# Attention megakernel: channel-interleaved layout for the q, k, o weights and the output, regrouped start-up loads, and second-half probability splitting in pairs

A Trainium2 kernel in raw Bass, reviewed for correctness before it was run.

## The reference

~~~python
import numpy as np
import jax
import jax.numpy as jnp
def _softmax(x, axis=-1):
    return jax.nn.softmax(x, axis=axis)
def _gelu(x):
    return jax.nn.gelu(x, approximate=True)
def _silu(x):
    return jax.nn.silu(x)
def _sigmoid(x):
    return jax.nn.sigmoid(x)
def _layernorm(x, axis=-1, eps=1e-5):
    m = jnp.mean(x, axis=axis, keepdims=True)
    v = jnp.var(x, axis=axis, keepdims=True)
    return (x - m) / jnp.sqrt(v + eps)
def _scatter_add(tgt, idx, src, axis=0):
    return tgt.at[idx].add(src)
def _segment_sum(src, seg, n):
    return jax.ops.segment_sum(src, seg, n)
kernel_name = 'mk_conv_seq_d1_conv_nchw512_364b45'
def setup_inputs(seed: int = 0):
    np.random.seed(seed)
    _w = jnp.asarray
    def _rec_inputs():
        import jax
        import jax.numpy as jnp
        _gk = jax.random.key(seed)
        x = 7.22e-05 + 1 * jax.random.normal(jax.random.fold_in(_gk, 1), (16, 512, 32, 32), jnp.float32)
        return x
    x = _rec_inputs()
    def _L0_conv_setup():
        import jax, jax.numpy as jnp
        import numpy as np
        NUM_GROUPS = 32
        EPS = 1e-06
        def group_norm(x, gamma, beta):
            B, C, H, W = x.shape
            xg = x.reshape(B, NUM_GROUPS, C // NUM_GROUPS, H, W)
            mean = jnp.mean(xg, axis=(2, 3, 4), keepdims=True)
            var = jnp.var(xg, axis=(2, 3, 4), keepdims=True)
            xn = ((xg - mean) * jax.lax.rsqrt(var + EPS)).reshape(B, C, H, W)
            return xn * gamma[None, :, None, None] + beta[None, :, None, None]
        def conv1x1(x, w, b):
            return jnp.einsum('oc,bchw->bohw', w, x) + b[None, :, None, None]
        key = jax.random.key(seed)
        ks = jax.random.split(key, 10)
        B, C, H, W = (16, 512, 32, 32)
        s = 1.0 / np.sqrt(C)
        inp = {'hidden_states': jax.random.normal(ks[0], (B, C, H, W), dtype=jnp.float32), 'norm_gamma': jnp.ones((C,), dtype=jnp.float32), 'norm_beta': jnp.zeros((C,), dtype=jnp.float32), 'wq': jax.random.normal(ks[1], (C, C), dtype=jnp.float32) * s, 'bq': jnp.zeros((C,), dtype=jnp.float32), 'wk': jax.random.normal(ks[2], (C, C), dtype=jnp.float32) * s, 'bk': jnp.zeros((C,), dtype=jnp.float32), 'wv': jax.random.normal(ks[3], (C, C), dtype=jnp.float32) * s, 'bv': jnp.zeros((C,), dtype=jnp.float32), 'wo': jax.random.normal(ks[4], (C, C), dtype=jnp.float32) * s, 'bo': jnp.zeros((C,), dtype=jnp.float32)}
        return inp
    _L0_conv_all = _L0_conv_setup()
    _L0_conv_in = {k: v for k, v in _L0_conv_all.items() if k in ('norm_gamma', 'norm_beta', 'wq', 'bq', 'wk', 'bk', 'wv', 'bv', 'wo', 'bo', )}
    del _L0_conv_all
    return {
        "x": x,
        "L0_conv_norm_gamma": _L0_conv_in["norm_gamma"],
        "L0_conv_norm_beta": _L0_conv_in["norm_beta"],
        "L0_conv_wq": _L0_conv_in["wq"],
        "L0_conv_bq": _L0_conv_in["bq"],
        "L0_conv_wk": _L0_conv_in["wk"],
        "L0_conv_bk": _L0_conv_in["bk"],
        "L0_conv_wv": _L0_conv_in["wv"],
        "L0_conv_bv": _L0_conv_in["bv"],
        "L0_conv_wo": _L0_conv_in["wo"],
        "L0_conv_bo": _L0_conv_in["bo"],
    }
def reference(x, L0_conv_norm_gamma, L0_conv_norm_beta, L0_conv_wq, L0_conv_bq, L0_conv_wk, L0_conv_bk, L0_conv_wv, L0_conv_bv, L0_conv_wo, L0_conv_bo):
    import jax
    import jax.numpy as jnp
    def _L0_conv_ref(hidden_states, norm_gamma, norm_beta, wq, bq, wk, bk, wv, bv, wo, bo):
        import jax, jax.numpy as jnp
        import numpy as np
        NUM_GROUPS = 32
        EPS = 1e-06
        def group_norm(x, gamma, beta):
            B, C, H, W = x.shape
            xg = x.reshape(B, NUM_GROUPS, C // NUM_GROUPS, H, W)
            mean = jnp.mean(xg, axis=(2, 3, 4), keepdims=True)
            var = jnp.var(xg, axis=(2, 3, 4), keepdims=True)
            xn = ((xg - mean) * jax.lax.rsqrt(var + EPS)).reshape(B, C, H, W)
            return xn * gamma[None, :, None, None] + beta[None, :, None, None]
        def conv1x1(x, w, b):
            return jnp.einsum('oc,bchw->bohw', w, x) + b[None, :, None, None]
        residual = hidden_states
        h = group_norm(hidden_states, norm_gamma, norm_beta)
        q = conv1x1(h, wq, bq)
        k = conv1x1(h, wk, bk)
        v = conv1x1(h, wv, bv)
        B, C, H, W = q.shape
        N = H * W
        qf = q.reshape(B, C, N)
        kf = k.reshape(B, C, N)
        vf = v.reshape(B, C, N)
        scale = float(C) ** (-0.5)
        attn = jnp.einsum('bci,bcj->bij', qf, kf) * scale
        attn = jax.nn.softmax(attn, axis=2)
        out = jnp.einsum('bcj,bij->bci', vf, attn).reshape(B, C, H, W)
        out = conv1x1(out, wo, bo)
        return residual + out
    def _gn(v, G=32, eps=1e-5):
        B_, C_, H_, W_ = v.shape
        g = v.reshape(B_, G, C_ // G, H_, W_)
        m = jnp.mean(g, axis=(2, 3, 4), keepdims=True)
        s = jnp.var(g, axis=(2, 3, 4), keepdims=True)
        return ((g - m) / jnp.sqrt(s + eps)).reshape(v.shape)
    def _ln_c(v, eps=1e-6):
        m = jnp.mean(v, axis=1, keepdims=True)
        s = jnp.var(v, axis=1, keepdims=True)
        return (v - m) / jnp.sqrt(s + eps)
    def _ln_t(v, eps=1e-5):
        m = jnp.mean(v, axis=-1, keepdims=True)
        s = jnp.var(v, axis=-1, keepdims=True)
        return (v - m) / jnp.sqrt(s + eps)
    def _to_tokens(v):
        B_, C_, H_, W_ = v.shape
        return v.reshape(B_, C_, H_ * W_).transpose(0, 2, 1)
    def _from_tokens(t, like):
        B_, C_, H_, W_ = like.shape
        return t.transpose(0, 2, 1).reshape(B_, C_, H_, W_)
    x = _L0_conv_ref(x, L0_conv_norm_gamma, L0_conv_norm_beta, L0_conv_wq, L0_conv_bq, L0_conv_wk, L0_conv_bk, L0_conv_wv, L0_conv_bv, L0_conv_wo, L0_conv_bo)
    return x
_drawn_inputs = setup_inputs
def setup_inputs(seed=0):
    import zlib
    import numpy as np
    out = dict(_drawn_inputs(seed))
    spreads = {'L0_conv_norm_gamma': (1.0, 0.2),
     'L0_conv_norm_beta': (0.0, 0.1),
     'L0_conv_bq': (0.0, 0.8),
     'L0_conv_bk': (0.0, 0.8),
     'L0_conv_bv': (0.0, 0.1),
     'L0_conv_bo': (0.0, 0.1)}
    factors = {}
    for name, (base, spread) in spreads.items():
        noise = np.random.default_rng([zlib.crc32(name.encode()), seed]).standard_normal(out[name].shape)
        drawn = base * np.exp(spread * noise) if base else spread * noise
        out[name] = jnp.asarray(drawn.astype(out[name].dtype))
    for name, factor in factors.items():
        out[name] = (out[name] * factor).astype(out[name].dtype)
    return out
~~~

## The kernel before

This version passed the check below.

Parts that the change does not touch are left out, as marked.

~~~python
from contextlib import ExitStack
import concourse.bass as bass
from concourse import mybir
F32 = mybir.dt.float32
F32R = mybir.dt.float32r
ALU = mybir.AluOpType
ACT = mybir.ActivationFunctionType
MAX_ALL = bass.bass_isa.ReduceOp.max
ADD_ALL = bass.bass_isa.ReduceOp.add
AX = mybir.AxisListType
P = 128
GROUPS = 32
EPS = 1e-6
A11, A12, A22, S1, S2, S3, S4 = range(7)
OF_H = {1: A11, 2: A12, 3: S4, 4: A22, 5: S1, 6: S2, 7: S3}
OF_T = {2: 0, 3: 1, 1: 2, 4: 3, 6: 4, 5: 5, 7: 6}
T_ORDER = (4, 5, 2, 7, 6, 1, 3)
T_AT = {p: n + 1 for n, p in enumerate(T_ORDER)}
W_ORDER = (2, 1, 3, 4, 5, 7, 6)
W_AT = {p: n + 1 for n, p in enumerate(W_ORDER)}
H_ORDER = (A22, A12, A11, S1, S3, S2, S4)
H_AT = {x: n + 1 for n, x in enumerate(H_ORDER)}
H_FIRST = (A22, S1, A12, S3, S2, A11, S4)
H_FIRST_AT = {x: n + 1 for n, x in enumerate(H_FIRST)}
H_FIRST_HIGH = (A22, A12, S1, S3, A11, S2, S4)
H_FIRST_HIGH_AT = {x: n + 1 for n, x in enumerate(H_FIRST_HIGH)}
S_ORDER = tuple((7, q) for q in range(4)) + tuple(
    (p, q) for pair in ((0, 1), (2, 3)) for p in (1, 6, 5, 3, 2, 4) for q in pair)
S_AT = {pq: n + 1 for n, pq in enumerate(S_ORDER)}
C_ORDER = ("D3", "D1", "D2", "B11", "B22", "B21")
C_AT = {x: n + 1 for n, x in enumerate(C_ORDER)}
PRODUCT_OF = {"D3": 7, "D1": 5, "D2": 6, "B11": 1, "B22": 3, "D4": 4, "B21": 2}
L_ORDER = ("D3", "D4", "B11", "D2", "D1", "B22", "B21")
L_AT = {PRODUCT_OF[x]: n + 1 for n, x in enumerate(L_ORDER)}
G_ORDER = ("D3", "D1", "D2", "D4", "B11", "B22", "B21")
G_AT = {PRODUCT_OF[x]: n + 1 for n, x in enumerate(G_ORDER)}
V_ORDER = tuple((p, q) for p in (7, 1, 6, 5, 3, 4, 2) for q in range(4))
V_AT = {pq: n + 1 for n, pq in enumerate(V_ORDER)}
VA_ORDER = tuple((x, r) for x in ("C22", "C21", "C11") for r in range(2))
VA_AT = {xr: n + 1 for n, xr in enumerate(VA_ORDER)}
VG_ORDER = (("C22", 0), ("C12", 0), ("C12", 1), ("C22", 1), ("C21", 0), ("C21", 1), ("C11", 0), ("C11", 1))
VG_AT = {xr: n + 1 for n, xr in enumerate(VG_ORDER)}
VL_ORDER = (("C12", 0), ("C22", 0), ("C12", 1), ("C21", 0), ("C22", 1), ("C21", 1), ("C11", 0), ("C11", 1))
VL_AT = {xr: n + 1 for n, xr in enumerate(VL_ORDER)}
J_ORDER = (4, 5, 6, 7, 0, 1, 2, 3)
G_PAIRS = (2, 3, 0, 1)
ADD_ORDER = tuple((x, q) for pair in ((0, 1), (2, 3)) for x in ("C22", "C11", "C21") for q in pair)
ADD_AT = {xq: n + 1 for n, xq in enumerate(ADD_ORDER)}
def attention_program(nc, x, gamma, beta, wq, bq, wk, wv, bv, wo, bo, out):
    B, C, H, W = x.shape
    N = H * W
    KC = C // P
    NJ = N // P
    HALF = N // 2
    QUARTER = C // 2
    CG = C // GROUPS
    SCALE = float(C) ** -0.5
    PIECES = N * KC // HALF
    BLOCK = 32
    assert HALF == 512 and C == 512 and NJ == 2 * KC and P % CG == 0 and B >= 2
    x_d = x.rearrange("b (k p) h w -> b p k (h w)", p=P)
    out_d = out.rearrange("b (k p) h w -> b k p (h w)", p=P)
    w_d = {n: a.rearrange("(k p) n -> p k n", p=P) for n, a in (("q", wq), ("k", wk), ("v", wv), ("o", wo))}
    bq_d, *vec_d = [a.rearrange("(k p) -> p k", p=P) for a in (bq, gamma, beta, bo)]
    TW = 7 * 2 * QUARTER
    kept_t = nc.dram_tensor("kept_t", [P, 2, TW], F32).ap()
    kept_v = nc.dram_tensor("kept_v", [P, 2, TW], F32).ap()
    with ExitStack() as ctx:
        def sb(name, shape, dt=F32):
            return ctx.enter_context(nc.sbuf_tensor(name, [P, *shape], dt))
        def sem(name):
            return ctx.enter_context(nc.semaphore(name))
# ... lines 73 to 119 left out
        psum = ctx.enter_context(nc.psum_tensor("psum", [P, 8, 512], F32))
# ... lines 121 to 140 left out
        def v_block(a, x, r):
            rows = slice((KC if x in ("C21", "C22") else 0) + 2 * r, (KC if x in ("C21", "C22") else 0) + 2 * r + 2)
            return a[:, rows, slice(QUARTER, C) if x in ("C12", "C22") else slice(0, QUARTER)]
        def o_bank(n):
            return bank[n]
        bq_in, vec_in, bv_in = sem("bq_in"), sem("vec_in"), sem("bv_in")
        wo_in = [sem(f"wo_in{o}") for o in range(KC)]
        wv_in = [sem(f"wv_in{o}") for o in range(KC)]
        wk_in = [sem(f"wk_in{o}") for o in range(KC)]
        wq_in = [sem(f"wq_in{o}") for o in range(KC)]
        x0_in = [sem(f"x0_in{k}") for k in range(KC)]
        piece_in = [sem(f"piece_in{n}") for n in range(6)]
        full_in = [sem(f"full_in{k}") for k in range(KC)]
        kept_t_out, kept_v_out, wt_in, wvs_in = (sem(n) for n in ("kept_t_out", "kept_v_out", "wt_in", "wvs_in"))
        rest_in = sem("rest_in")
        out_stored = [sem(f"out_stored{n}") for n in range(8)]
# ... lines 157 to 187 left out
            return b * per_image + step
        def t_count(b, first, per_row, r, step):
            return 2 * (step - 1) + r + 1 if first else count(b, 2 * per_row, per_row * r + step)
        MAX_STEPS, SUM_STEPS = 7, 6
        @block.sync
        def _(sp):
            for o in range(KC):
                sp.dma_start(wk_raw[:, o, :], w_d["k"][:, o, :]).then_inc(wk_in[o], 16)
                sp.dma_start(wq_raw[:, o, :], w_d["q"][:, o, :]).then_inc(wq_in[o], 16)
            sp.dma_start(bq_s[:], bq_d, allow_slow_non_contiguous=True).then_inc(bq_in, 16)
            for k in (2, 3, 0, 1):
                sp.dma_start(full[:, k, :], x_d[0][:, k, :]).then_inc(x0_in[k], 16)
            for o in range(KC):
                sp.dma_start(wo_raw[:, o, :], w_d["o"][:, o, :]).then_inc(wo_in[o], 16)
            for n, a in enumerate(vec_d):
                sp.dma_start(vecs[:, n, :], a, allow_slow_non_contiguous=True).then_inc(vec_in, 16)
            for o in range(KC):
                sp.dma_start(wv_raw[:, o, :], w_d["v"][:, o, :]).then_inc(wv_in[o], 16)
            sp.wait_ge(wv_split, KC)
            sp.dma_start(bv_rows, bv.partition_broadcast(P)).then_inc(bv_in, 16)
            sp.wait_ge(wt_split, 7)
            sp.dma_start(kept_t, w_split[:].bitcast(F32)).then_inc(kept_t_out, 16)
            def image(b, more, first=False):
                sp.dma_start(out_d[b], x_d[b].rearrange("p k n -> k p n")).then_inc(rest_in, 16)
                def piece(n):
                    k, half = divmod(n, 2)
                    sp.dma_start(pieces[n % 6],
                                 x_d[b + 1][:, k, half * HALF:(half + 1) * HALF]).then_inc(piece_in[n % 6], 16)
                if more and not first:
                    sp.wait_ge(h_split, count(b, 7, 7))
# ... lines 218 to 229 left out
                if more:
# ... lines 231 to 236 left out
                    for k, x in ((3, None), (2, "C22"), (1, "C21"), (0, "C11")):
                        if x:
                            sp.wait_ge(v_split, count(b, 8, VL_AT[x, 1]))
                        sp.dma_start(full[:, k, :], x_d[b + 1][:, k, :]).then_inc(full_in[k], 16)
                    sp.wait_ge(v_summed, count(b, 28, 28))
                    if first:
                        sp.wait_ge(kept_v_out, 16)
                    sp.dma_start(w_split[:].bitcast(F32), kept_t).then_inc(wt_in, 16)
                else:
                    sp.wait_ge(h_split, count(b, 7, 7))
                    sp.dma_start(rest, x_d[b][:, KC - 1, HALF:N]).then_inc(rest_held, 16)
                    sp.wait_ge(rest_in, count(b, 16, 16))
                    sp.wait_ge(last_added, 1)
                    sp.dma_start(out_d[b, KC - 1, :, HALF:N], scaled(2 * KC - 1)).then_inc(last_stored, 16)
            image(0, True, True)
            with sp.Fori(1, B - 1) as b:
                image(b, True)
# ... lines 254 to 258 left out
        def _(pool):
# ... lines 260 to 265 left out
            def low_wv(o):
                pool.wait_ge(wv_high, o + 1)
                nc.gpsimd.tensor_tensor(wvs_lo[:, o, :], wv_raw[:, o, :], wvs_hi[:, o, :].bitcast(F32),
                                        ALU.subtract).then_inc(wv_split, 1)
            def deviation(b):
                pool.wait_ge(var_set, count(b, 1, 1))
# ... lines 272 to 278 left out
            deviation(0)
            pool.wait_ge(vec_in, 16 * len(vec_d))
            pool.wait_ge(rstd_set, 1)
            nc.gpsimd.tensor_tensor(h_scale[:], gamma_s, rstd[:], ALU.mult).then_inc(scale_step, 1)
            pool.wait_ge(scale_step, 1)
            nc.gpsimd.tensor_tensor(mean_scaled[:], chan_g_kv[:, :, 0], h_scale[:], ALU.mult).then_inc(scale_step, 1)
            pool.wait_ge(scale_step, 2)
            nc.gpsimd.tensor_tensor(h_shift[:], beta_s, mean_scaled[:], ALU.subtract).then_inc(scale_step, 1)
            for o in range(KC):
                low_wv(o)
            prime()
            def image(b, more):
                for half in range(2):
                    pool.wait_ge(max_step, count(b, MAX_STEPS, MAX_STEPS))
# ... lines 293 to 299 left out
                for half in range(2):
# ... lines 301 to 303 left out
                    nc.gpsimd.partition_all_reduce(wide[:, half, :], red[:, half, :], P, ADD_ALL).then_inc(sum_all, 1)
                pool.wait_ge(rest_in, count(b, 16, 16))
                for n in range(2 * KC if more else 2 * KC - 1):
                    half, c = divmod(n, KC)
# ... lines 308 to 312 left out
        def _(pe):
            def product(o, a_hi, a_lo, b_hi, b_lo, start, stop):
                nc.tensor.matmul(o, a_hi, b_hi, start=start, stop=False, skip_group_check=True)
                nc.tensor.matmul(o, a_hi, b_lo, start=False, stop=False, skip_group_check=True)
                return nc.tensor.matmul(o, a_lo, b_hi, start=False, stop=stop, skip_group_check=True)
            def cols(n):
                return slice(n * P, (n + 1) * P)
            pe.wait_ge(filler_set, 1)
            for _ in range(12):
                nc.tensor.matmul(bank[7], h_hi[:, 0, 0, 0:P], h_hi[:, 0, 0, :], start=True, stop=True,
                                 skip_group_check=True)
            for o in range(KC):
                pe.wait_ge(wk_split, o + 1)
                pe.wait_ge(wq_split, o + 1)
                for c in range(KC):
                    mm = product(bank[c], wq_hi[:, o, cols(c)], wq_lo[:, o, cols(c)],
                                 wk_hi[:, o, :], wk_lo[:, o, :], o == 0, o == KC - 1)
                    if o == KC - 1:
                        mm.then_inc(wkq_summed, 1)
            pe.wait_ge(consts_set, 4)
            for c in range(KC):
                pe.wait_ge(wo_in[c], 16)
            for n in range(KC):
                for c in range(KC):
                    mm = nc.tensor.transpose(bank[KC + n][:, cols(c)], wo_raw[:, c, cols(n)], ident[:])
                mm.then_inc(wo_turned, 1)
            pe.wait_ge(wot_split, 1)
            pe.wait_ge(bias_step, 2)
# ... lines 341 to 436 left out
            def v_product(q, p):
                at = (alpha_v if p in (1, 6, 5, 3) else gamma_v)[q // 2] + q % 2
                for k in range(2):
                    mm = product(bank[at][:, 0:QUARTER], h_hi[:, OF_H[p], k, cols(q)], h_lo[:, OF_H[p], k, cols(q)],
                                 wt_hi[:, p - 1, k, :], wt_lo[:, p - 1, k, :],
                                 k == 0 and p in (7, 1, 2), k == 1 and p in (3, 4, 2))
                mm.then_inc(v_summed, 1)
            def make_v(b, first=False):
                if first:
# ... lines 446 to 463 left out
            def outputs_0(b):
                for n, j in enumerate(J_ORDER):
                    if n == 0:
                        pe.wait_ge(v_split, count(b, 8, max(VL_AT["C12", 1], VL_AT["C21", 0], VL_AT["C22", 0])))
                    elif n == 2:
                        pe.wait_ge(v_split, count(b, 8, max(VL_AT["C21", 1], VL_AT["C22", 1])))
                    elif n in (4, 6):
                        pe.wait_ge(v_split, count(b, 8, VL_AT["C11", n // 2 - 2]))
                    pe.wait_ge(p_split, count(b, 16, n + 1))
                    for c in range(KC):
                        mm = product(o_bank(c)[:], v_hi[:, j, cols(c)], v_lo[:, j, cols(c)],
                                     p_hi[:, j, :], p_lo[:, j, :], n == 0, n == NJ - 1)
                        if n == NJ - 1:
                            mm.then_inc(o_summed, 1)
                    if n < NJ - 1:
                        mm.then_inc(p_used, 1)
            def outputs_1(b):
                for c in range(KC):
                    for n, j in enumerate(J_ORDER):
                        if c == 0:
                            pe.wait_ge(p_split, count(b, 16, NJ + n + 1))
                        mm = product(o_bank(KC + c)[:], v_hi[:, j, cols(c)], v_lo[:, j, cols(c)],
                                     p_hi[:, j, :], p_lo[:, j, :], n == 0, n == NJ - 1)
                    mm.then_inc(o_summed, 1)
            def image(b, more, first=False):
                if first:
                    make_first_t()
# ... lines 491 to 500 left out
                image(b, True)
            image(B - 1, False)
        @block.scalar
        def _(act):
            nc.scalar.preload_act_table(ACT.Exp)
            for o in range(KC):
                act.wait_ge(wk_in[o], 16)
                nc.scalar.copy(wk_hi[:, o, :], wk_raw[:, o, :]).then_inc(wk_high, 1)
                act.wait_ge(wq_in[o], 16)
                nc.scalar.copy(wq_hi[:, o, :], wq_raw[:, o, :]).then_inc(wq_high, 1)
            def normalise(b, k):
                act.wait_ge(scale_step, count(b, 3, 3))
                nc.scalar.activation(full[:, k, :], full[:, k, :], ACT.Identity, bias=h_shift[:, k:k + 1],
                                     scale=h_scale[:, k:k + 1]).then_inc(h_full, 1)
            def high_h(b, n, first=False):
                a = (H_FIRST if first else H_ORDER)[n]
                if a in (A11, A12, A22):
                    act.wait_ge(h_full, 2 if first and a == A22 else count(b, KC, KC))
                else:
                    act.wait_ge(h_summed, count(b, 4, {S1: 1, S3: 2, S2: 3, S4: 4}[a]))
                nc.scalar.copy(h_hi[:, a, :, :], (first_blocks if first else blocks)[a]).then_inc(h_high, 1)
            def high_wt(p):
                if p in (4, 5, 6, 7):
# ... lines 524 to 526 left out
                nc.scalar.activation(wt_hi[:, p - 1, :, :], wt_from[p], ACT.Identity,
                                     scale=-1.0 if p == 2 else 1.0).then_inc(wt_high, 1)
            act.wait_ge(bq_in, 16)
            for o in range(KC):
                nc.scalar.activation(bias_terms[o], wk_raw[:, o, :], ACT.Identity,
                                     scale=bq_s[:, o:o + 1]).then_inc(terms_set, 1)
            act.wait_ge(wkq_summed, 2)
            act.wait_ge(bias_step, 1)
            nc.scalar.copy(b12_copy, b12).then_inc(b12_copied, 1)
            for o in range(KC):
                act.wait_ge(wo_turned, o + 1)
                nc.scalar.copy(wot_hi[:, o, :], bank[KC + o]).then_inc(wot_high, 1)
            for o in range(KC):
                act.wait_ge(wv_in[o], 16)
                nc.scalar.copy(wvs_hi[:, o, :], wv_raw[:, o, :]).then_inc(wv_high, 1)
                if o == 0:
                    act.wait_ge(bias_summed, 1)
                    nc.scalar.copy(t_bias[:], bank[KC][:, 0:KC]).then_inc(t_bias_set, 1)
            for k in (2, 3):
                normalise(0, k)
# ... lines 547 to 552 left out
            def copy_wov(k):
                act.wait_ge(wov_summed, KC)
                if k > 1:
                    act.wait_ge(h_split, 7)
                nc.scalar.copy(wov[k // 2][:, k % 2, :], bank[KC + k]).then_inc(wov_copied, 1)
            def high_wv(n):
                p = W_ORDER[n]
# ... lines 560 to 563 left out
                if p in (4, 5, 6, 7):
                    act.wait_ge(wdv_set, {5: 1, 6: 2, 7: 3, 4: 4}[p])
                nc.scalar.copy(wt_hi[:, p - 1, :, :], wv_from[p]).then_inc(wvs_high, 1)
            def snap(b, r, n, name, at, first=False):
                act.wait_ge(t_summed, t_count(b, first, 7, r, at))
                if r == 1 and not first:
                    act.wait_ge(t_added, count(b, 12, C_AT[{"a": "D3", "b": "D2", "y": "D1"}[name]]))
                elif r == 1:
                    act.wait_ge(h_summed, 2)
                    act.wait_ge(h_split, 1)
                nc.scalar.copy(t_snap(first, r, name), bank[alpha_t[r]][:]).then_inc(t_snapped, 1)
            def high_t(b, r, name, first=False):
                p = PRODUCT_OF[name]
                if name == "D4":
                    act.wait_ge(t_summed, t_count(b, first, 7, r, T_AT[3]))
                    nc.scalar.copy(t_hi[:, OF_T[p], r, :], bank[alpha_t[r]][:]).then_inc(t_high, 1)
                else:
                    act.wait_ge(t_added, t_count(b, first, 6, r, C_AT[name]))
                    nc.scalar.copy(t_hi[:, OF_T[p], r, :], t_sum(first, r, name)).then_inc(t_high, 1)
            def snap_v(b, n, r):
                act.wait_ge(v_summed, count(b, 28, V_AT[(1, 6, 5)[n], 2 * r + 1]))
                act.wait_ge(s_added, count(b, 12, 12))
                nc.scalar.copy(v_snap(n, r), v_pair(alpha_v[r])).then_inc(v_snapped, 1)
            def high_v(b, x, r):
                if x == "C12":
                    act.wait_ge(v_summed, count(b, 28, V_AT[3, 2 * r + 1]))
                    of = v_pair(alpha_v[r])
                else:
                    act.wait_ge(v_added, count(b, 6, VA_AT[x, r]))
                    of = v_snap(v_sums[x], r)
                nc.scalar.copy(v_block(v_hi, x, r), of).then_inc(v_high, 1)
            def exponentials(b, half, n):
                j = half * NJ + 2 * G_PAIRS[n]
                act.wait_ge(centred, count(b, 8, half * 4 + n + 1))
                nc.scalar.activation(scores[:, j:j + 2, :], scores[:, j:j + 2, :], ACT.Exp,
                                     scale=SCALE).then_inc(exp_set, 1)
            def high_p(b, half, n):
                j = J_ORDER[n]
                act.wait_ge(exp_set, count(b, 8, half * 4 + n // 2 + 1))
                if half == 1 and n < NJ - 1:
                    act.wait_ge(p_used, count(b, NJ - 1, n + 1))
                elif half == 1:
                    act.wait_ge(o_summed, count(b, 8, KC))
                nc.scalar.copy(p_hi[:, j, :], scores[:, half * NJ + j, :]).then_inc(p_high, 1)
            def bias_output(b, n, last=False):
                c = n % KC
                act.wait_ge(o_scaled, count(b, 8, (0 if last else 8) + n + 1))
                nc.scalar.activation(scaled(n), scaled(n), ACT.Identity,
                                     bias=out_bias[:, c:c + 1]).then_inc(o_done, 1)
            def first_parts():
# ... lines 614 to 655 left out
            def image(b, more, first=False):
# ... lines 657 to 664 left out
                for pair in range(2):
                    for n, p in enumerate((1, 6, 5)):
                        for q in (2 * pair, 2 * pair + 1):
                            act.wait_ge(s_summed, count(b, 28, S_AT[p, q]))
                            if pair == 1:
                                act.wait_ge(s_added, count(b, 12, ADD_AT[("C11", "C21", "C22")[n], q - 2]))
                            nc.scalar.copy(snap_s(q, n), bank[alpha_s[q % 2]][:]).then_inc(s_snapped, 1)
                    for q in (2 * pair, 2 * pair + 1):
                        act.wait_ge(s_summed, count(b, 28, S_AT[3, q]))
                        act.wait_ge(t_split, count(b, 14, 14))
                        nc.scalar.copy(scores[:, NJ + q, :], bank[alpha_s[q % 2]][:]).then_inc(c12_copied, 1)
                    if first and pair == 0:
                        for n in range(3, 7):
# ... lines 678 to 684 left out
                exponentials(b, 0, 1)
                snap_v(b, 2, 1)
                high_v(b, "C22", 0)
                high_v(b, "C12", 0)
                exponentials(b, 0, 2)
                high_v(b, "C12", 1)
                high_p(b, 0, 0)
                high_p(b, 0, 1)
                high_v(b, "C22", 1)
                high_v(b, "C21", 0)
                exponentials(b, 0, 3)
                high_p(b, 0, 2)
                high_v(b, "C21", 1)
                high_p(b, 0, 3)
                high_v(b, "C11", 0)
                high_p(b, 0, 4)
                high_v(b, "C11", 1)
                for n in range(5, NJ):
                    high_p(b, 0, n)
                def next_full(k):
                    act.wait_ge(full_in[k], count(b, 16, 16))
                    normalise(b + 1, k)
                for n in range(4):
                    if more and n:
                        next_full(4 - n)
                    exponentials(b, 1, n)
                for n in range(NJ):
                    high_p(b, 1, n)
                    if more and n == 2:
                        next_full(0)
                    if more and 3 <= n < 6:
                        act.wait_ge(v_summed, count(b, 28, 28))
                        high_h(b + 1, n - 3)
                if more:
                    for n in range(3, 7):
                        high_h(b + 1, n)
                if first:
                    act.wait_ge(biases_set, 2)
                for n in range(KC):
# ... lines 724 to 732 left out
        def _(dve):
# ... lines 734 to 756 left out
            def group_variance(b):
# ... lines 758 to 760 left out
                nc.vector.tensor_tensor(diff[:], chan_kv[:, :, 0], chan_g_kv[:, :, 0],
                                        ALU.subtract).then_inc(group_step, 1)
                dve.wait_ge(group_step, count(b, 10, 5))
                nc.vector.tensor_tensor(square[:, 0:KC], diff[:], diff[:], ALU.mult).then_inc(group_step, 1)
# ... lines 765 to 769 left out
            def affine(b):
# ... lines 771 to 775 left out
                dve.wait_ge(scale_step, count(b, 3, 2))
                nc.vector.tensor_tensor(h_shift[:], beta_s, mean_scaled[:], ALU.subtract).then_inc(scale_step, 1)
            def sum_h(b, n, first=False):
                blocks_ = first_blocks if first else blocks
# ... lines 780 to 782 left out
                elif n == 1:
                    nc.vector.tensor_tensor(blocks[S3], blocks[A11], a21, ALU.subtract).then_inc(h_summed, 1)
                elif n == 2:
                    dve.wait_ge(h_summed, count(b, 4, 1))
                    nc.vector.tensor_tensor(blocks[S2], blocks[S1], blocks[A11], ALU.subtract).then_inc(h_summed, 1)
                else:
                    dve.wait_ge(h_summed, count(b, 4, 3))
                    nc.vector.tensor_tensor(blocks_[S4], blocks[A12], blocks[S2], ALU.subtract).then_inc(h_summed, 1)
            def low_h(b, n, first=False):
                a = (H_FIRST if first else H_ORDER)[n]
# ... lines 793 to 795 left out
                nc.vector.tensor_tensor(h_lo[:, a, :, :], (first_blocks if first else blocks)[a], h_hi[:, a, :, :].bitcast(F32),
                                        ALU.subtract).then_inc(h_split, 1)
            nc.vector.memset(h_hi[:, 0, 0, :].bitcast(F32), 0.0).then_inc(filler_set, 1)
            nc.vector.memset(chan[:], 0.0).then_inc(zeros_set, 1)
            nc.vector.memset(square[:], 0.0).then_inc(zeros_set, 1)
            for o in range(KC):
                dve.wait_ge(wk_high, o + 1)
                nc.vector.tensor_tensor(wk_lo[:, o, :], wk_raw[:, o, :], wk_hi[:, o, :].bitcast(F32),
                                        ALU.subtract).then_inc(wk_split, 1)
                dve.wait_ge(wq_high, o + 1)
                nc.vector.tensor_tensor(wq_lo[:, o, :], wq_raw[:, o, :], wq_hi[:, o, :].bitcast(F32),
                                        ALU.subtract).then_inc(wq_split, 1)
            for n in (4, 5, 6, 7, 0, 1, 2, 3):
                dve.wait_ge(x0_in[n // 2], 16)
# ... lines 810 to 814 left out
            for o in range(KC):
                dve.wait_ge(wot_high, o + 1)
                nc.vector.tensor_tensor(wot_lo[:, o, :], bank[KC + o], wot_hi[:, o, :].bitcast(F32),
                                        ALU.subtract).then_inc(wot_split, 1)
            dve.wait_ge(wkq_summed, KC)
            dve.wait_ge(wq_split, KC)
            dve.wait_ge(b12_copied, 1)
            nc.vector.tensor_tensor(d1, b12_copy, b11, ALU.subtract).then_inc(wd_set, 1)
            dve.wait_ge(wd_set, 1)
            nc.vector.tensor_tensor(d2, b22, d1, ALU.subtract).then_inc(wd_set, 1)
            nc.vector.tensor_tensor(d3, b22, b12_copy, ALU.subtract).then_inc(wd_set, 1)
            dve.wait_ge(wd_set, 3)
            nc.vector.tensor_tensor(neg_d4, b21, d2, ALU.subtract).then_inc(wd_set, 1)
            dve.wait_ge(t_bias_set, 1)
            nc.vector.tensor_tensor(t_step[:], t_bias[:, 2:4], t_bias[:, 0:2], ALU.subtract).then_inc(biases_set, 1)
            for p in W_ORDER:
                dve.wait_ge(wt_high, max(W_AT[p], 3))
                if p == 2:
                    nc.vector.scalar_tensor_tensor(wt_lo[:, p - 1, :, :], wt_from[p], -1.0,
                                                   wt_hi[:, p - 1, :, :].bitcast(F32), ALU.mult,
                                                   ALU.subtract).then_inc(wt_split, 1)
                else:
                    nc.vector.tensor_tensor(wt_lo[:, p - 1, :, :], wt_from[p], wt_hi[:, p - 1, :, :].bitcast(F32),
                                            ALU.subtract).then_inc(wt_split, 1)
            low_h(0, 0, True)
            dve.wait_ge(wt_split, 7)
# ... lines 841 to 872 left out
            def low_t(b, r, name, first=False):
# ... lines 874 to 876 left out
                nc.vector.tensor_tensor(t_lo[:, OF_T[p], r, :], of, t_hi[:, OF_T[p], r, :].bitcast(F32),
                                        ALU.subtract).then_inc(t_split, 1)
            def row_dots(c):
                if c:
# ... lines 881 to 884 left out
            def make_first_t():
                low_h(0, 1, True)
                low_h(0, 2, True)
                dve.wait_ge(bv_in, 16)
                dve.wait_ge(vec_in, 16 * len(vec_d))
                for c in (0, 1):
                    row_dots(c)
# ... lines 892 to 950 left out
            def add_s(b, name, q):
# ... lines 952 to 958 left out
                else:
                    dve.wait_ge(s_summed, count(b, 28, S_AT[4, q]))
                    o, n, at = KC + q, 1, gamma_s_[q]
                nc.vector.tensor_tensor(scores[:, o, :], bank[at][:], snap_s(q, n), ALU.add).then_inc(s_added, 1)
            halves = scores[:].rearrange("p (s j) n -> p s j n", s=2)
            def maximum(b, step, j):
# ... lines 965 to 968 left out
            def centre(b, half, n):
                dve.wait_ge(max_all, count(b, 2, half + 1))
                j = half * NJ + 2 * G_PAIRS[n]
                nc.vector.tensor_tensor(scores[:, j:j + 2, :], scores[:, j:j + 2, :],
                                        wide[:, half, :].unsqueeze(1).to_broadcast([P, 2, HALF]),
                                        ALU.subtract).then_inc(centred, 1)
            def low_p(b, half, n):
                j = J_ORDER[n]
                dve.wait_ge(p_high, count(b, 16, half * NJ + n + 1))
                nc.vector.tensor_tensor(p_lo[:, j, :], scores[:, half * NJ + j, :], p_hi[:, j, :].bitcast(F32),
                                        ALU.subtract).then_inc(p_split, 1)
            def add_v(b, x, r):
                o = v_snap(v_sums[x], r)
                dve.wait_ge(v_snapped, count(b, 6, 2 * v_sums[x] + r + 1))
                dve.wait_ge(v_summed, count(b, 28, V_AT[{"C22": 5, "C21": 4, "C11": 2}[x], 2 * r + 1]))
                nc.vector.tensor_tensor(o, v_pair(gamma_v[r]), o, ALU.add).then_inc(v_added, 1)
            def low_v(b, x, r):
                dve.wait_ge(v_high, count(b, 8, VG_AT[x, r]))
                if x == "C12":
                    of = v_pair(alpha_v[r])
                else:
                    dve.wait_ge(v_added, count(b, 6, VA_AT[x, r]))
                    of = v_snap(v_sums[x], r)
                nc.vector.tensor_tensor(v_block(v_lo, x, r), of, v_block(v_hi, x, r).bitcast(F32),
                                        ALU.subtract).then_inc(v_split, 1)
            def add_up(b, half):
                dve.wait_ge(p_split, count(b, 16, half * NJ + NJ))
                e = scores[:, half * NJ:(half + 1) * NJ, :]
                at = count(b, SUM_STEPS, 3 * half)
                nc.vector.tensor_tensor(e[:, 0:4, :], e[:, 0:4, :], e[:, 4:8, :], ALU.add).then_inc(sum_step, 1)
                dve.wait_ge(sum_step, at + 1)
                nc.vector.tensor_tensor(e[:, 0:2, :], e[:, 0:2, :], e[:, 2:4, :], ALU.add).then_inc(sum_step, 1)
                dve.wait_ge(sum_step, at + 2)
                nc.vector.tensor_tensor(red[:, half, :], e[:, 0, :], e[:, 1, :], ALU.add).then_inc(sum_step, 1)
            def inverse(b, half):
# ... lines 1004 to 1010 left out
                nc.vector.transpose(wide[:, half, :].rearrange("p (n s) -> p n s", s=BLOCK),
                                    column[:].unsqueeze(2).to_broadcast([P, HALF // BLOCK, BLOCK])).then_inc(inv_set, 1)
            def output(b, n):
                half, c = divmod(n, KC)
# ... lines 1015 to 1017 left out
            def low_wv(n):
                p = W_ORDER[n]
                dve.wait_ge(wvs_high, n + 1)
                nc.vector.tensor_tensor(wt_lo[:, p - 1, :, :], wv_from[p], wt_hi[:, p - 1, :, :].bitcast(F32),
                                        ALU.subtract).then_inc(wvs_split, 1)
            def first_weights():
                dve.wait_ge(t_split, 14)
                dve.wait_ge(wov_copied, KC)
                v12, v11, v21, v22 = high(wov[0]), low(wov[0]), low(wov[1]), high(wov[1])
                nc.vector.tensor_tensor(wov_d[0], v12, v11, ALU.subtract).then_inc(wdv_set, 1)
                dve.wait_ge(wdv_set, 1)
                nc.vector.tensor_tensor(wov_d[1], v22, wov_d[0], ALU.subtract).then_inc(wdv_set, 1)
                nc.vector.tensor_tensor(wov_d[2], v22, v12, ALU.subtract).then_inc(wdv_set, 1)
                dve.wait_ge(wdv_set, 2)
                nc.vector.tensor_tensor(wov_d[3], v21, wov_d[1], ALU.subtract).then_inc(wdv_set, 1)
                dve.wait_ge(wdv_set, 4)
                for n in range(3):
                    low_wv(n)
            def image(b, more, first=False):
# ... lines 1037 to 1085 left out
                centre(b, 0, 3)
                add_v(b, "C22", 1)
                low_v(b, "C12", 0)
                low_v(b, "C22", 0)
                low_v(b, "C12", 1)
                add_v(b, "C21", 0)
                low_p(b, 0, 0)
                add_v(b, "C21", 1)
                low_v(b, "C21", 0)
                low_p(b, 0, 1)
                low_v(b, "C22", 1)
                add_v(b, "C11", 0)
                low_v(b, "C21", 1)
                add_v(b, "C11", 1)
                low_p(b, 0, 2)
                low_p(b, 0, 3)
                low_v(b, "C11", 0)
                low_v(b, "C11", 1)
                for n in range(4, NJ):
                    low_p(b, 0, n)
                    if more and n == 5:
                        affine(b + 1)
                for n in range(4):
                    centre(b, 1, n)
                add_up(b, 0)
                for j in range(4):
                    low_p(b, 1, j)
                for n in range(4, NJ):
                    low_p(b, 1, n)
                if more:
                    for n in range(3):
                        low_h(b + 1, n)
                    dve.wait_ge(sum_step, count(b, SUM_STEPS, 3))
                    for n in range(4):
                        sum_h(b + 1, n)
# ... lines 1121 to 1134 left out
                if not more:
                    dve.wait_ge(o_scaled, count(b, 8, 4 * KC))
                    dve.wait_ge(rest_held, 16)
                    nc.vector.scalar_tensor_tensor(scaled(2 * KC - 1), scaled(2 * KC - 1), out_bias[:, KC - 1:KC], rest,
                                                   ALU.add, ALU.add).then_inc(last_added, 1)
# ... lines 1140 to 1143 left out
_TAKEN = {"x": "x", "L0_conv_norm_gamma": "gamma", "L0_conv_norm_beta": "beta", "L0_conv_wq": "wq",
          "L0_conv_bq": "bq", "L0_conv_wk": "wk", "L0_conv_wv": "wv", "L0_conv_bv": "bv",
          "L0_conv_wo": "wo", "L0_conv_bo": "bo"}
def kernel(**inputs):
# ... lines 1148 to 1152 left out
    for name, short in _TAKEN.items():
        a = np.ascontiguousarray(inputs[name])
        arrays[f"in_{short}"] = a
        args[short] = nc.dram_tensor(f"in_{short}", a.shape, mybir.dt.from_np(a.dtype), kind="ExternalInput").ap()
    shape = arrays["in_x"].shape
    args["out"] = nc.dram_tensor("out", shape, F32, kind="ExternalOutput").ap()
# ... lines 1159 to 1162 left out
~~~

## The change

The change makes the start-up loads larger and more contiguous. Rows of wq, wk and wo are laid out as `(p k)`, so each partition reads one contiguous run; wo arrives in one DMA, wk and wq in three each, and gamma, beta and bo load from the scalar queue. The output, its residual slice and bo follow the same channel interleaving. In the second half of each image the high and low parts of the probabilities are made two tiles at a time, which cuts ACT and DVE instructions from 16 to 12 per image.

~~~diff
--- before.py
+++ after.py
@@ -55,14 +55,19 @@
     QUARTER = C // 2
     CG = C // GROUPS
     SCALE = float(C) ** -0.5
     PIECES = N * KC // HALF
+    PARTS = NJ + NJ // 2
+    LOADS = (slice(0, 1), slice(1, 2), slice(2, KC))
     BLOCK = 32
     assert HALF == 512 and C == 512 and NJ == 2 * KC and P % CG == 0 and B >= 2
     x_d = x.rearrange("b (k p) h w -> b p k (h w)", p=P)
-    out_d = out.rearrange("b (k p) h w -> b k p (h w)", p=P)
-    w_d = {n: a.rearrange("(k p) n -> p k n", p=P) for n, a in (("q", wq), ("k", wk), ("v", wv), ("o", wo))}
-    bq_d, *vec_d = [a.rearrange("(k p) -> p k", p=P) for a in (bq, gamma, beta, bo)]
+    x_rows, out_rows = (a.rearrange("b c h w -> b c (h w)") for a in (x, out))
+    rest_d, out_d = (a.rearrange("b (p k) h w -> b k p (h w)", k=KC) for a in (x, out))
+    w_d = {n: a.rearrange("(p k) n -> p k n", k=KC) for n, a in (("q", wq), ("k", wk), ("o", wo))}
+    wv_d = wv.rearrange("(k p) n -> p k n", p=P)
+    bq_d, bo_d = (a.rearrange("(p k) -> p k", k=KC) for a in (bq, bo))
+    vec_d = [a.rearrange("(k p) -> p k", p=P) for a in (gamma, beta)] + [bo_d]
     TW = 7 * 2 * QUARTER
     kept_t = nc.dram_tensor("kept_t", [P, 2, TW], F32).ap()
     kept_v = nc.dram_tensor("kept_v", [P, 2, TW], F32).ap()
     with ExitStack() as ctx:
@@ -143,12 +148,12 @@
             return a[:, rows, slice(QUARTER, C) if x in ("C12", "C22") else slice(0, QUARTER)]
         def o_bank(n):
             return bank[n]
         bq_in, vec_in, bv_in = sem("bq_in"), sem("vec_in"), sem("bv_in")
-        wo_in = [sem(f"wo_in{o}") for o in range(KC)]
+        wo_in = sem("wo_in")
         wv_in = [sem(f"wv_in{o}") for o in range(KC)]
-        wk_in = [sem(f"wk_in{o}") for o in range(KC)]
-        wq_in = [sem(f"wq_in{o}") for o in range(KC)]
+        wk_in = [sem(f"wk_in{n}") for n in range(len(LOADS))]
+        wq_in = [sem(f"wq_in{n}") for n in range(len(LOADS))]
         x0_in = [sem(f"x0_in{k}") for k in range(KC)]
         piece_in = [sem(f"piece_in{n}") for n in range(6)]
         full_in = [sem(f"full_in{k}") for k in range(KC)]
         kept_t_out, kept_v_out, wt_in, wvs_in = (sem(n) for n in ("kept_t_out", "kept_v_out", "wt_in", "wvs_in"))
@@ -190,26 +195,23 @@
             return 2 * (step - 1) + r + 1 if first else count(b, 2 * per_row, per_row * r + step)
         MAX_STEPS, SUM_STEPS = 7, 6
         @block.sync
         def _(sp):
-            for o in range(KC):
-                sp.dma_start(wk_raw[:, o, :], w_d["k"][:, o, :]).then_inc(wk_in[o], 16)
-                sp.dma_start(wq_raw[:, o, :], w_d["q"][:, o, :]).then_inc(wq_in[o], 16)
+            for n, rows in enumerate(LOADS):
+                sp.dma_start(wk_raw[:, rows, :], w_d["k"][:, rows, :]).then_inc(wk_in[n], 16)
+                sp.dma_start(wq_raw[:, rows, :], w_d["q"][:, rows, :]).then_inc(wq_in[n], 16)
             sp.dma_start(bq_s[:], bq_d, allow_slow_non_contiguous=True).then_inc(bq_in, 16)
             for k in (2, 3, 0, 1):
                 sp.dma_start(full[:, k, :], x_d[0][:, k, :]).then_inc(x0_in[k], 16)
+            sp.dma_start(wo_raw, w_d["o"]).then_inc(wo_in, 16)
             for o in range(KC):
-                sp.dma_start(wo_raw[:, o, :], w_d["o"][:, o, :]).then_inc(wo_in[o], 16)
-            for n, a in enumerate(vec_d):
-                sp.dma_start(vecs[:, n, :], a, allow_slow_non_contiguous=True).then_inc(vec_in, 16)
-            for o in range(KC):
-                sp.dma_start(wv_raw[:, o, :], w_d["v"][:, o, :]).then_inc(wv_in[o], 16)
+                sp.dma_start(wv_raw[:, o, :], wv_d[:, o, :]).then_inc(wv_in[o], 16)
             sp.wait_ge(wv_split, KC)
             sp.dma_start(bv_rows, bv.partition_broadcast(P)).then_inc(bv_in, 16)
             sp.wait_ge(wt_split, 7)
             sp.dma_start(kept_t, w_split[:].bitcast(F32)).then_inc(kept_t_out, 16)
             def image(b, more, first=False):
-                sp.dma_start(out_d[b], x_d[b].rearrange("p k n -> k p n")).then_inc(rest_in, 16)
+                sp.dma_start(out_rows[b], x_rows[b]).then_inc(rest_in, 16)
                 def piece(n):
                     k, half = divmod(n, 2)
                     sp.dma_start(pieces[n % 6],
                                  x_d[b + 1][:, k, half * HALF:(half + 1) * HALF]).then_inc(piece_in[n % 6], 16)
@@ -243,9 +245,9 @@
                         sp.wait_ge(kept_v_out, 16)
                     sp.dma_start(w_split[:].bitcast(F32), kept_t).then_inc(wt_in, 16)
                 else:
                     sp.wait_ge(h_split, count(b, 7, 7))
-                    sp.dma_start(rest, x_d[b][:, KC - 1, HALF:N]).then_inc(rest_held, 16)
+                    sp.dma_start(rest, rest_d[b, KC - 1, :, HALF:N]).then_inc(rest_held, 16)
                     sp.wait_ge(rest_in, count(b, 16, 16))
                     sp.wait_ge(last_added, 1)
                     sp.dma_start(out_d[b, KC - 1, :, HALF:N], scaled(2 * KC - 1)).then_inc(last_stored, 16)
             image(0, True, True)
@@ -317,9 +319,9 @@
                 return nc.tensor.matmul(o, a_lo, b_hi, start=False, stop=stop, skip_group_check=True)
             def cols(n):
                 return slice(n * P, (n + 1) * P)
             pe.wait_ge(filler_set, 1)
-            for _ in range(12):
+            for _ in range(8):
                 nc.tensor.matmul(bank[7], h_hi[:, 0, 0, 0:P], h_hi[:, 0, 0, :], start=True, stop=True,
                                  skip_group_check=True)
             for o in range(KC):
                 pe.wait_ge(wk_split, o + 1)
@@ -329,10 +331,9 @@
                                  wk_hi[:, o, :], wk_lo[:, o, :], o == 0, o == KC - 1)
                     if o == KC - 1:
                         mm.then_inc(wkq_summed, 1)
             pe.wait_ge(consts_set, 4)
-            for c in range(KC):
-                pe.wait_ge(wo_in[c], 16)
+            pe.wait_ge(wo_in, 16)
             for n in range(KC):
                 for c in range(KC):
                     mm = nc.tensor.transpose(bank[KC + n][:, cols(c)], wo_raw[:, c, cols(n)], ident[:])
                 mm.then_inc(wo_turned, 1)
@@ -468,9 +469,9 @@
                     elif n == 2:
                         pe.wait_ge(v_split, count(b, 8, max(VL_AT["C21", 1], VL_AT["C22", 1])))
                     elif n in (4, 6):
                         pe.wait_ge(v_split, count(b, 8, VL_AT["C11", n // 2 - 2]))
-                    pe.wait_ge(p_split, count(b, 16, n + 1))
+                    pe.wait_ge(p_split, count(b, PARTS, n + 1))
                     for c in range(KC):
                         mm = product(o_bank(c)[:], v_hi[:, j, cols(c)], v_lo[:, j, cols(c)],
                                      p_hi[:, j, :], p_lo[:, j, :], n == 0, n == NJ - 1)
                         if n == NJ - 1:
@@ -480,9 +481,9 @@
             def outputs_1(b):
                 for c in range(KC):
                     for n, j in enumerate(J_ORDER):
                         if c == 0:
-                            pe.wait_ge(p_split, count(b, 16, NJ + n + 1))
+                            pe.wait_ge(p_split, count(b, PARTS, NJ + n // 2 + 1))
                         mm = product(o_bank(KC + c)[:], v_hi[:, j, cols(c)], v_lo[:, j, cols(c)],
                                      p_hi[:, j, :], p_lo[:, j, :], n == 0, n == NJ - 1)
                     mm.then_inc(o_summed, 1)
             def image(b, more, first=False):
@@ -503,11 +504,11 @@
         @block.scalar
         def _(act):
             nc.scalar.preload_act_table(ACT.Exp)
             for o in range(KC):
-                act.wait_ge(wk_in[o], 16)
+                act.wait_ge(wk_in[min(o, len(LOADS) - 1)], 16)
                 nc.scalar.copy(wk_hi[:, o, :], wk_raw[:, o, :]).then_inc(wk_high, 1)
-                act.wait_ge(wq_in[o], 16)
+                act.wait_ge(wq_in[min(o, len(LOADS) - 1)], 16)
                 nc.scalar.copy(wq_hi[:, o, :], wq_raw[:, o, :]).then_inc(wq_high, 1)
             def normalise(b, k):
                 act.wait_ge(scale_step, count(b, 3, 3))
                 nc.scalar.activation(full[:, k, :], full[:, k, :], ACT.Identity, bias=h_shift[:, k:k + 1],
@@ -529,8 +530,10 @@
             act.wait_ge(bq_in, 16)
             for o in range(KC):
                 nc.scalar.activation(bias_terms[o], wk_raw[:, o, :], ACT.Identity,
                                      scale=bq_s[:, o:o + 1]).then_inc(terms_set, 1)
+            for n, a in enumerate(vec_d):
+                act.dma_start(vecs[:, n, :], a, allow_slow_non_contiguous=True).then_inc(vec_in, 16)
             act.wait_ge(wkq_summed, 2)
             act.wait_ge(bias_step, 1)
             nc.scalar.copy(b12_copy, b12).then_inc(b12_copied, 1)
             for o in range(KC):
@@ -596,16 +599,20 @@
                 j = half * NJ + 2 * G_PAIRS[n]
                 act.wait_ge(centred, count(b, 8, half * 4 + n + 1))
                 nc.scalar.activation(scores[:, j:j + 2, :], scores[:, j:j + 2, :], ACT.Exp,
                                      scale=SCALE).then_inc(exp_set, 1)
-            def high_p(b, half, n):
+            def high_p(b, n):
                 j = J_ORDER[n]
-                act.wait_ge(exp_set, count(b, 8, half * 4 + n // 2 + 1))
-                if half == 1 and n < NJ - 1:
-                    act.wait_ge(p_used, count(b, NJ - 1, n + 1))
-                elif half == 1:
+                act.wait_ge(exp_set, count(b, 8, n // 2 + 1))
+                nc.scalar.copy(p_hi[:, j, :], scores[:, j, :]).then_inc(p_high, 1)
+            def high_pair(b, n):
+                j = 2 * G_PAIRS[n]
+                act.wait_ge(exp_set, count(b, 8, 4 + n + 1))
+                if n < 3:
+                    act.wait_ge(p_used, count(b, NJ - 1, 2 * n + 2))
+                else:
                     act.wait_ge(o_summed, count(b, 8, KC))
-                nc.scalar.copy(p_hi[:, j, :], scores[:, half * NJ + j, :]).then_inc(p_high, 1)
+                nc.scalar.copy(p_hi[:, j:j + 2, :], scores[:, NJ + j:NJ + j + 2, :]).then_inc(p_high, 1)
             def bias_output(b, n, last=False):
                 c = n % KC
                 act.wait_ge(o_scaled, count(b, 8, (0 if last else 8) + n + 1))
                 nc.scalar.activation(scaled(n), scaled(n), ACT.Identity,
@@ -687,35 +694,37 @@
                 high_v(b, "C22", 0)
                 high_v(b, "C12", 0)
                 exponentials(b, 0, 2)
                 high_v(b, "C12", 1)
-                high_p(b, 0, 0)
-                high_p(b, 0, 1)
+                high_p(b, 0)
+                high_p(b, 1)
                 high_v(b, "C22", 1)
                 high_v(b, "C21", 0)
                 exponentials(b, 0, 3)
-                high_p(b, 0, 2)
+                high_p(b, 2)
                 high_v(b, "C21", 1)
-                high_p(b, 0, 3)
+                high_p(b, 3)
                 high_v(b, "C11", 0)
-                high_p(b, 0, 4)
+                high_p(b, 4)
                 high_v(b, "C11", 1)
                 for n in range(5, NJ):
-                    high_p(b, 0, n)
+                    high_p(b, n)
                 def next_full(k):
                     act.wait_ge(full_in[k], count(b, 16, 16))
                     normalise(b + 1, k)
                 for n in range(4):
                     if more and n:
                         next_full(4 - n)
                     exponentials(b, 1, n)
-                for n in range(NJ):
-                    high_p(b, 1, n)
+                for n in range(4):
+                    high_pair(b, n)
+                    if more and n == 1:
+                        next_full(0)
+                        act.wait_ge(v_summed, count(b, 28, 28))
+                        high_h(b + 1, 0)
                     if more and n == 2:
-                        next_full(0)
-                    if more and 3 <= n < 6:
-                        act.wait_ge(v_summed, count(b, 28, 28))
-                        high_h(b + 1, n - 3)
+                        high_h(b + 1, 1)
+                        high_h(b + 1, 2)
                 if more:
                     for n in range(3, 7):
                         high_h(b + 1, n)
                 if first:
@@ -971,13 +980,18 @@
                 j = half * NJ + 2 * G_PAIRS[n]
                 nc.vector.tensor_tensor(scores[:, j:j + 2, :], scores[:, j:j + 2, :],
                                         wide[:, half, :].unsqueeze(1).to_broadcast([P, 2, HALF]),
                                         ALU.subtract).then_inc(centred, 1)
-            def low_p(b, half, n):
+            def low_p(b, n):
                 j = J_ORDER[n]
-                dve.wait_ge(p_high, count(b, 16, half * NJ + n + 1))
-                nc.vector.tensor_tensor(p_lo[:, j, :], scores[:, half * NJ + j, :], p_hi[:, j, :].bitcast(F32),
+                dve.wait_ge(p_high, count(b, PARTS, n + 1))
+                nc.vector.tensor_tensor(p_lo[:, j, :], scores[:, j, :], p_hi[:, j, :].bitcast(F32),
                                         ALU.subtract).then_inc(p_split, 1)
+            def low_pair(b, n):
+                j = 2 * G_PAIRS[n]
+                dve.wait_ge(p_high, count(b, PARTS, NJ + n + 1))
+                nc.vector.tensor_tensor(p_lo[:, j:j + 2, :], scores[:, NJ + j:NJ + j + 2, :],
+                                        p_hi[:, j:j + 2, :].bitcast(F32), ALU.subtract).then_inc(p_split, 1)
             def add_v(b, x, r):
                 o = v_snap(v_sums[x], r)
                 dve.wait_ge(v_snapped, count(b, 6, 2 * v_sums[x] + r + 1))
                 dve.wait_ge(v_summed, count(b, 28, V_AT[{"C22": 5, "C21": 4, "C11": 2}[x], 2 * r + 1]))
@@ -991,9 +1005,9 @@
                     of = v_snap(v_sums[x], r)
                 nc.vector.tensor_tensor(v_block(v_lo, x, r), of, v_block(v_hi, x, r).bitcast(F32),
                                         ALU.subtract).then_inc(v_split, 1)
             def add_up(b, half):
-                dve.wait_ge(p_split, count(b, 16, half * NJ + NJ))
+                dve.wait_ge(p_split, count(b, PARTS, (NJ, PARTS)[half]))
                 e = scores[:, half * NJ:(half + 1) * NJ, :]
                 at = count(b, SUM_STEPS, 3 * half)
                 nc.vector.tensor_tensor(e[:, 0:4, :], e[:, 0:4, :], e[:, 4:8, :], ALU.add).then_inc(sum_step, 1)
                 dve.wait_ge(sum_step, at + 1)
@@ -1088,31 +1102,29 @@
                 low_v(b, "C12", 0)
                 low_v(b, "C22", 0)
                 low_v(b, "C12", 1)
                 add_v(b, "C21", 0)
-                low_p(b, 0, 0)
+                low_p(b, 0)
                 add_v(b, "C21", 1)
                 low_v(b, "C21", 0)
-                low_p(b, 0, 1)
+                low_p(b, 1)
                 low_v(b, "C22", 1)
                 add_v(b, "C11", 0)
                 low_v(b, "C21", 1)
                 add_v(b, "C11", 1)
-                low_p(b, 0, 2)
-                low_p(b, 0, 3)
+                low_p(b, 2)
+                low_p(b, 3)
                 low_v(b, "C11", 0)
                 low_v(b, "C11", 1)
                 for n in range(4, NJ):
-                    low_p(b, 0, n)
+                    low_p(b, n)
                     if more and n == 5:
                         affine(b + 1)
                 for n in range(4):
                     centre(b, 1, n)
                 add_up(b, 0)
-                for j in range(4):
-                    low_p(b, 1, j)
-                for n in range(4, NJ):
-                    low_p(b, 1, n)
+                for n in range(4):
+                    low_pair(b, n)
                 if more:
                     for n in range(3):
                         low_h(b + 1, n)
                     dve.wait_ge(sum_step, count(b, SUM_STEPS, 3))
~~~

## The check

The check is the build for the chip, then a run in the instruction-level simulator with its race detector on. The run must end, and the outputs must be finite and agree with the reference within bounds. The ways it can end:

A. it passes
B. a data race: two accesses to the same memory (SBUF, PSUM or DRAM) that nothing orders, a PSUM bank conflict among them
C. a semaphore race: a wait that different increments can meet, or an increment or clear that is not ordered with a wait and can change what the wait sees
D. deadlock or hang: instructions wait on each other for ever, whether the build finds the cycle, the simulator stops, or the run times out
E. NaN or inf turns up in an output or on the way
F. wrong values: finite, but they differ from the reference by more than the check allows
G. a read of memory that was never written or still holds another tile's data, or an access out of bounds
H. the build refuses the kernel: no space, an operand or instruction that the hardware rules do not allow, or a check of the builder such as low-precision accumulation
I. the chip stops the program with an error

## The review, before the run

**Channel permutation (largest semantic risk).** wq, wk and bq all become `(p k)`.
- Their row axis is only contracted: `wq_hi[:, o, cols(c)]` against `wk_hi[:, o, :]`, and `bias_terms[o]` as `wk_raw[:, o, :]` scaled by `bq_s[:, o:o + 1]`. One permutation on all three cancels.
- Their columns are input channels and still match `x_d`, which stays `(k p)`.
- For wo, the transpose puts `wo[4p+c, 128n+i]` at row i, column `128c+p` of `bank[KC+n]`. The contracted axis is still `128n+i`, and `wv_d` is deliberately kept `(k p)`.
- The output columns become `128c+p`, meaning channel `4p+c`. `outputs_0` and `outputs_1` put `cols(c)` on partitions, and `out_d` is now `b (p k) h w -> b k p (h w)`, which is the same channel.
- bo uses `(p k)`. `rest` now comes from `rest_d[b, KC - 1, :, HALF:N]`, so the last tile's residual matches. gamma and beta keep `(k p)` with h. The order in `vec_d` is still gamma, beta, bo.
- The Wo·bv term needs `row_dots` to read `wo_raw[:, c, :]` row by row. That body is not shown, but its index c matches bo.

**Residual in DRAM.** `out_rows[b]` from `x_rows[b]` covers the whole image. Pool and the last SP store both wait `rest_in` before touching `out_d`. The tiles interleave rows but stay byte-disjoint; the two column halves already interleaved before the change.

**p_high and p_split counts.** ACT issues 8 `high_p` and 4 `high_pair` per image; DVE issues 8 `low_p` and 4 `low_pair`. That is 12 each, equal to `PARTS`.
- Half 0 waits n+1. `low_pair` waits `NJ + n + 1`, giving 9 to 12.
- `outputs_1` waits `NJ + n // 2 + 1`, giving 9, 9, 10, 10, 11, 11, 12, 12.
- `add_up` waits 8 and then 12. All visible users were converted.
- Pair starts `2 * G_PAIRS[n]` are 4, 6, 0, 2, exactly `J_ORDER[2n]` and its successor.
- `exp_set` at `4 + n + 1` covers both source tiles.

**Overwriting p_hi and p_lo in half 1.** `p_used` rises after steps 0 to 6, seven per image. A pair needs steps 2n and 2n+1, and the wait is `2 * n + 2`: 2, 4, 6. The last pair needs step 7 and waits `o_summed` at `KC`, the four closing matmuls of `outputs_0`. `low_pair` follows through `p_high`. Reuse by the next image rests on the unchanged output chain.

**ACT order and deadlock.** `next_full(0)`, the `v_summed` wait and `high_h(b + 1, 0)` now follow pair 1; `high_h` 1 and 2 follow pair 2. One `v_summed` wait covers all later `high_h` calls, because ACT is in order. These need `full_in`, which hangs on DVE `v_split`, and `scale_step`, which hangs on `affine(b + 1)` in half 0. Both come before `low_pair` in DVE order. Pairs 2 and 3 need `outputs_0`, which needs half-0 `p_split` and `v_split`. No cycle appears.

**Start-up loads.**
- `LOADS` gives three semaphores; ACT indexes `min(o, 2)`, so o = 2 and 3 both wait for the DMA that brings both rows.
- `wo_in` is one DMA and one wait of 16.
- The three vector DMAs move to ACT after `bias_terms`; `vec_in` still totals 48. They are issued before ACT waits on anything that needs them.
- HWDGE may be issued from ACT, as the Trainium skill's DMA page states.
- Fewer filler matmuls change timing only.

**Operands.** The paired copy and subtract use `[P, 2, 512]` on SBUF operands, the same shape as `exponentials` and `centre`. Dtypes and bitcasts match the single-tile form.

**Least trust.** `sp.dma_start(wo_raw, w_d["o"])` passes `wo_raw` without a slice, and its definition is not shown. `bv_rows` and `rest` are passed the same way, so it is probably a view. An unseen user of the old `wo_in[c]` or of a 16-per-image count would also fail, but none is visible.

Chances: A 86%, B 4%, C 1%, D 2%, E 1%, F 3%, G 1%, H 2%, I 0%.

Forecast: A.

## The result

The version passed the check. It also gave the right result on a Trainium2 chip.

## Which parts matter

Each of these was run through the same check:

- the change without its part at lines 194 to 247 (from `for o in range(KC):`) of the kernel before: was refused by the build ("IndexError: list index out of range /   line 1174, in kernel: attention_program(nc, **args) /   line 197, in attention_program: @block.sync")

## Why

**Layout.** The `(p k)` order leaves the values unchanged where an axis is only summed over and every operand of the sum has that order, or where every user of a stored axis moved too.
- The row axis of wq and wk is contracted in the products that raise `wkq_summed`, and `bq_s` scales the same rows of `wk_raw`. All three now read `(p k)`, so the permutation cancels. Their columns are untouched and still meet `x_d`.
- For wo the permuted rows become output channels, so partition p of output tile c holds channel 4p + c. The store `out_d`, the slice `rest_d[b, KC - 1, :, HALF:N]` and `bo_d` use that order.
- wo's columns meet wv's rows in a sum, and neither moved: `wv_d` keeps `(k p)`. gamma and beta also keep it, because they scale `full`, loaded from `x_d`.

Leaving `rest` on `x_d`, or moving wv as well, would have given finite wrong values (not run).

**Residual.** `sp.dma_start(out_rows[b], x_rows[b])` writes the image that later writes touch. Pool has `pool.wait_ge(rest_in, count(b, 16, 16))` before its output loop, and SP has the same wait before its last store.

**Counts over an image.** Eight `high_p` and four `high_pair` raise `p_high` 12 times; eight `low_p` and four `low_pair` raise `p_split` 12 times. `PARTS` is 8 + 4. `low_pair` waits for 9 to 12, `outputs_1` waits for `NJ + n // 2 + 1`, and `add_up` waits for 8 and 12.

Suppose `outputs_0` had kept 16. In image 1 its step 7 would wait for 16 + 8 = 24, which is image 1's last pair. That pair waits in `high_pair` for `o_summed`, which `outputs_0` raises only in its step 7, behind that wait. The waiter stands before the increment in PE order, so the program would hang (not run).

**Overwriting in pairs.** `high_pair` n writes the two tiles that `outputs_0` read at steps 2n and 2n + 1, since `2 * G_PAIRS[n]` is 4, 6, 0, 2 and `J_ORDER` is 4, 5, 6, 7, 0, 1, 2, 3. The wait `2 * n + 2` covers both steps. Step 7 raises no `p_used`, so the last pair waits for `o_summed`. `low_pair` follows through `p_high`. A wait of 2n + 1 would have let the copy overwrite the second tile while PE may still read it (not run).

**ACT order.** `next_full(0)` comes before `high_h(b + 1, 0)`, which needs all four `h_full`. The load it waits for is released by `v_split`, and on DVE every `low_v` stands before the first `low_pair`. The single `v_summed` wait stands before all three early `high_h` calls on the in-order ACT stream.

**Loads.** `wk_in` and `wq_in` now hold three semaphores, and ACT maps rows 2 and 3 to the third with `min(o, len(LOADS) - 1)`. The run without the part at lines 194 to 247 was refused with "list index out of range". The old loop there runs `wk_in[o]` over four rows, so index 3 does not exist. That run settles only that the list and the loads must change together. It stopped while the program was being built and says nothing of the layout or the counts, nor of the residual lines in the same part.

The three vector DMAs share `vec_in`, and the visible waits ask for the full `16 * len(vec_d)` = 48, never a part.

**Not settled.** No run leaves out the pairing, the layout or the ACT order alone. The argument for those rests on the code and on the pass. Bodies left out above, such as most of `row_dots` and Pool's output loop, are vouched for only by the pass.

## On a chip

This version also gave the right result on a Trainium2 chip, so the pass was borne out there as far as values go. Whether the regrouped loads and paired splits save time is not shown; the Trainium skill's DMA page says that larger transfers spread a roughly fixed cost per DMA.

## The review in hindsight

The forecast was right. Two steps decided it. The first was following each permuted axis to its end: "One permutation on all three cancels" for wq, wk and bq, and the same channel, 4p + c, for wo, `out_d`, bo and `rest`. The second was counting 12 increments against every visible wait, with the last pair's switch from `p_used` to `o_summed`.

The place of least trust, the unsliced `wo_raw`, proved harmless: the build accepted it.

One step is thin. "Reuse by the next image rests on the unchanged output chain" names no line. The `high_p` of the new version, like the half-0 branch before, waits only for `exp_set`, so the order against the previous image's `outputs_1` comes indirectly and was not traced. The pass agrees with the conclusion.

## What to carry to other kernels

When a load's row order is permuted, follow that axis to where it is summed or stored: a summed axis needs the same order on both operands, and a stored one needs it in the output, the bias and the residual. When two tiles are merged into one instruction, recount every wait on the semaphore it raises, and make the overwrite wait for the last reader of both tiles. When a list of semaphores gets shorter, change every loop that indexes it; here a left-over loop was refused at build.
